# A change to a kernel

A Trainium2 kernel in Tile for eight cores. Each change is traced through the code before it is run; then its result is given, and at the end why.

## The inputs

From the reference program:

~~~python
kernel_name = 'mk_seq_postln_d1_jaxref_r8_5fa99a'
~~~

The reference program's inputs, by name, type and shape, before any split over the cores:

~~~text
L0_attn_x: bfloat16 [8, 512, 128]
L0_attn_W_in: bfloat16 [512, 128]
L0_attn_conv_w: bfloat16 [256, 1, 4]
L0_attn_conv_b: bfloat16 [256]
L0_attn_W_xproj: bfloat16 [33, 256]
L0_attn_W_dt: bfloat16 [256, 1]
L0_attn_b_dt: bfloat16 [256]
L0_attn_A_log: bfloat16 [256, 16]
L0_attn_D: bfloat16 [256]
L0_attn_W_out: bfloat16 [128, 256]
L0_ffn_Wr: bfloat16 [128, 8]
L0_ffn_W1: bfloat16 [8, 128, 512]
L0_ffn_W2: bfloat16 [8, 512, 128]
~~~

## The kernel

This version passes the check below. Lines that stand in the diff are not repeated here, as marked.

~~~python
import concourse.bass as bass
from concourse import mybir
BF = mybir.dt.bfloat16
F32 = mybir.dt.float32
U32 = mybir.dt.uint32
Op = mybir.AluOpType
AF = mybir.ActivationFunctionType
P = 128
T = 512
# ... lines 10 to 25 stand in the diff
    x_in = ins["L0_attn_x"]
    out = outs[0]
    with tc.sbuf_pool(name="const", bufs=1) as cp, tc.sbuf_pool(name="work", bufs=2) as wp, \
            tc.tile_pool(name="dram", bufs=1, space=bass.MemoryType.DRAM) as dp, \
            tc.psum_pool(name="psd", bufs=3) as psd, tc.psum_pool(name="psy", bufs=1) as psy, \
            tc.psum_pool(name="psg", bufs=3) as psg, tc.manual_schedule():
        def gps(name="g"):
            return psg.tile([P, 512], F32, name=name, tag="g")
        def dps(name="d"):
# ... lines 35 to 58 stand in the diff
        V.memset(ones[:], 1.0)
        ident = cp.tile([P, P], BF, name="ident")
        G.affine_select(out=ident[:], in_=ones[:], compare_op=Op.is_equal, fill=0.0, base=0,
                        pattern=[[-1, P]], channel_multiplier=1)
        avg = cp.tile([P, P], BF, name="avg")
        V.memset(avg[:], 1.0 / P)
        iota8 = cp.tile([P, 8], F32, name="iota8")
        G.iota(iota8[:], pattern=[[1, 8]], base=0, channel_multiplier=0, allow_small_or_imprecise_dtypes=True)
        mhalf = cp.tile([P, 1], F32, name="mhalf")
        V.memset(mhalf[:], -0.5)
        xT = cp.tile([P, 3 + T], BF, name="xT")
        V.memset(xT[:, 0:3], 0.0)
        at = {}
        for g in range(4):
# ... lines 73 to 78 stand in the diff
        ps_x = gps("ps_xT")
# ... lines 80 to 131 stand in the diff
        bt = cp.tile([P, NT, NS], BF, name="bt")
        ps_bt = dps("ps_bt")
        for n in range(NT):
            for h in range(2):
                PE.matmul(ps_bt[:, n * NS:(n + 1) * NS], xc[:, h, n * P:(n + 1) * P], wxT[:, h, 1:17],
                          start=(h == 0), stop=(h == 1))
        V.tensor_copy(bt[:], ps_bt[:, :64].rearrange("p (n s) -> p n s", n=NT))
        ct = cp.tile([NS, T], BF, name="ct")
        ps_ct = dps("ps_ct")
# ... lines 141 to 146 stand in the diff
        for n in range(NT):
            c = cp.tile([P, NS, P], BF, name=f"cb{n}")
            SP.dma_start(out=c[:], in_=c_d[n].unsqueeze(0).broadcast_to([P, NS, P]))
            cb.append(c)
        w1 = cp.tile([P, 8, 512], BF, name="w1")
        SP.dma_start(out=w1[:], in_=ins["L0_ffn_W1"].rearrange("e d h -> d e h"))
        w2 = cp.tile([P, 8, 4, P], BF, name="w2")
        SP.dma_start(out=w2[:], in_=ins["L0_ffn_W2"].rearrange("e (p c) d -> p e c d", c=4))
        delta = cp.tile([P, 2, T], F32, name="delta")
        dx = cp.tile([P, 2, T], BF, name="dx")
        dxT = cp.tile([P, NT, 2, P], BF, name="dxT")
        for h in range(2):
            S.activation(delta[:, h, :], ps_dt[:], AF.Softplus, bias=bdt[:, h:h + 1], scale=wdf[:, h:h + 1])
        diagB = cp.tile([P, NT, NS, P], BF, name="diagB")
        def diag_b(n, g):
            s0, s1 = 4 * g, 4 * g + 4
# ... lines 163 to 336 stand in the diff
                PE.matmul(ys[n][:, h, :], dD[:, h, :], xc[:, h, n * P:(n + 1) * P],
# ... lines 338 to 379 stand in the diff
~~~

## The check

Each version is built for the chip and then run in the instruction-level simulator with its race detector on. The run must end, and the outputs must be finite and agree with the reference within bounds. A version can fail by a data race, a semaphore race, a deadlock, NaN or inf, wrong values, a read of memory that it has not written, or a refusal by the build. The simulator fills memory that was never written with NaN and refuses most reads of bytes that still belong to an earlier tile. Tile gives a tile its slot at its first write; tiles of one tag take their slots in the order in which the code first writes them, while other ready work may be reordered; a deadlock over slots is found when the kernel is built. The race detector takes semaphore waits and drains, with what follows from them, as order. Queue order serves between TensorE's matmuls and transposes, except in the row-tile case below; on another engine it does not order a compute instruction's write after an earlier compute instruction's read, whatever the distance. It also counts as data races, when nothing orders them, two engines on one PSUM bank and 32-partition quadrant, reads included; two matmuls from different row tiles of one tiling mode into one bank and quadrant; and two Pool instructions in which different Q7 cores both read or both write the same 16 partitions, the cores being counted from each operand's start partition. A wait on an engine's compute instruction covers its earlier compute instructions. Most reads of SBUF or PSUM bytes last written under another tensor's name are refused, padding included.

## Change 1, to the kernel above

~~~diff
--- before.py
+++ after.py
@@ -10,16 +10,99 @@
 NS = 16
 NT = 4
 EPS = 1e-5
-LAG = 3
-WARM = 20
+LAT = 200.0
+LAT_SAME = 127.0
+WARM = 27
+FILL = (3, 20, 28, 31)
+HC_V = {2, 6, 10, 14, 22, 31}
+X1_S = (True, True, False, False)
+RES_S = (True, True, True, False)
+BPOW = 0.0
 def input_shard_spec():
     return {"L0_attn_x": (("core_a", "core_b", "hbm"), None, None)}
 def bank_order():
-    first = [(0, 0), (1, 0)]
-    for q in range(2, 8):
-        first += [(q - 2, 1), (q, 0)]
-    first += [(6, 1), (7, 1)]
+    first = [(0, 0), (0, 1), (1, 0)]
+    for q in range(2, 6):
+        first += [(q, 0), (q - 1, 1)]
+    first += [(6, 0), (7, 0), (5, 1), (6, 1), (7, 1)]
     return first + [(q, 2) for q in range(8)] + [(q, 3) for q in range(8)]
+class Graph:
+    def __init__(self, pools, free):
+        self.tasks, self.pools, self.free = [], pools, dict(free)
+    def add(self, eng, dur, emit, deps=(), after=(), alloc=None, frees=None, ready=0.0, bias=0.0):
+        self.tasks.append(dict(eng=eng, dur=dur, emit=emit, deps=[d for d in deps if d is not None],
+                               after=[d for d in after if d is not None], alloc=alloc,
+                               frees=list(frees or ()), ready=ready, bias=bias))
+        return len(self.tasks) - 1
+    def order(self):
+        ts = self.tasks
+        n = len(ts)
+        succ = [[] for _ in range(n)]
+        for i, t in enumerate(ts):
+            for d in t["deps"]:
+                succ[d].append((i, LAT_SAME if ts[d]["eng"] == t["eng"] else LAT))
+            for d in t["after"]:
+                succ[d].append((i, 0))
+        level = [0.0] * n
+        deg = [len(x) for x in succ]
+        stack = [i for i in range(n) if not deg[i]]
+        while stack:
+            i = stack.pop()
+            for d in ts[i]["deps"] + ts[i]["after"]:
+                deg[d] -= 1
+                if not deg[d]:
+                    stack.append(d)
+            level[i] = ts[i]["dur"] + max([lat + level[j] for j, lat in succ[i]], default=0)
+        prio = [level[i] + ts[i]["bias"] for i in range(n)]
+        left = [len(t["deps"]) + len(t["after"]) for t in ts]
+        rdy = [t["ready"] for t in ts]
+        avail = {i for i in range(n) if not left[i]}
+        slots = {p: [0.0] * k for p, k in self.pools.items()}
+        start = [None] * n
+        line = {"hc": [i for i in range(n) if ts[i]["alloc"] == "hc"]}
+        while avail:
+            best = None
+            for i in avail:
+                t = ts[i]
+                r = max(rdy[i], self.free[t["eng"]])
+                if t["alloc"]:
+                    if not slots[t["alloc"]] or (t["alloc"] in line and line[t["alloc"]][0] != i):
+                        continue
+                    r = max(r, min(slots[t["alloc"]]))
+                if best is None or r < best:
+                    best = r
+            pick = None
+            for i in avail:
+                t = ts[i]
+                r = max(rdy[i], self.free[t["eng"]])
+                if t["alloc"]:
+                    if not slots[t["alloc"]] or (t["alloc"] in line and line[t["alloc"]][0] != i):
+                        continue
+                    r = max(r, min(slots[t["alloc"]]))
+                if r <= best and (pick is None or (prio[i], -i) > (prio[pick], -pick)):
+                    pick = i
+            t = ts[pick]
+            avail.discard(pick)
+            if t["alloc"]:
+                slots[t["alloc"]].remove(min(slots[t["alloc"]]))
+            start[pick] = best
+            if t["alloc"] in line:
+                line[t["alloc"]].pop(0)
+            end = best + t["dur"]
+            self.free[t["eng"]] = end
+            for p in t["frees"]:
+                slots[p].append(end + LAT)
+            for j, lat in succ[pick]:
+                rdy[j] = max(rdy[j], end + lat)
+                left[j] -= 1
+                if not left[j]:
+                    avail.add(j)
+        assert all(x is not None for x in start)
+        self.start = start
+        return sorted(range(n), key=lambda i: (start[i], i))
+    def emit(self):
+        for i in self.order():
+            self.tasks[i]["emit"]()
 def kernel(tc, ins, outs):
     nc = tc.nc
     V, S, G, PE, SP = nc.vector, nc.scalar, nc.gpsimd, nc.tensor, nc.sync
@@ -35,24 +118,24 @@
             return psd.tile([P, 512], F32, name=name, tag="db")
         x_tok = cp.tile([P, NT, P], BF, name="x_tok")
         SP.dma_start(out=x_tok[:], in_=x_in[0].rearrange("(p n) m -> p n m", n=NT))
+        alog = cp.tile([P, 2, NS], BF, name="alog")
+        S.dma_start(out=alog[:], in_=ins["L0_attn_A_log"].rearrange("(p h) s -> p h s", h=2))
+        cw = cp.tile([P, 2, 4], BF, name="cw")
+        SP.dma_start(out=cw[:], in_=ins["L0_attn_conv_w"].rearrange("(p h) o k -> p h (o k)", h=2))
         w_in = cp.tile([P, 2, 2, P], BF, name="w_in")
         S.dma_start(out=w_in[:], in_=ins["L0_attn_W_in"].rearrange("(z p h) m -> p z h m", z=2, h=2))
-        cw = cp.tile([P, 2, 4], BF, name="cw")
-        SP.dma_start(out=cw[:], in_=ins["L0_attn_conv_w"].rearrange("(p h) o k -> p h (o k)", h=2))
         wx = cp.tile([33, 2 * P], BF, name="wx")
-        S.dma_start(out=wx[:], in_=ins["L0_attn_W_xproj"][:, :])
-        alog = cp.tile([P, 2, NS], BF, name="alog")
-        SP.dma_start(out=alog[:], in_=ins["L0_attn_A_log"].rearrange("(p h) s -> p h s", h=2))
+        SP.dma_start(out=wx[:], in_=ins["L0_attn_W_xproj"][:, :])
         cbias = cp.tile([P, 2], BF, name="cbias")
         SP.dma_start(out=cbias[:], in_=ins["L0_attn_conv_b"].rearrange("(p h) -> p h", h=2))
         wdp = cp.tile([P, 2], BF, name="wdp")
         SP.dma_start(out=wdp[:], in_=ins["L0_attn_W_dt"].rearrange("(p h) o -> p (h o)", h=2))
         bdt = cp.tile([P, 2], BF, name="bdt")
         SP.dma_start(out=bdt[:], in_=ins["L0_attn_b_dt"].rearrange("(p h) -> p h", h=2))
+        wo = cp.tile([P, 2 * P], BF, name="wo")
+        SP.dma_start(out=wo[:], in_=ins["L0_attn_W_out"][:, :])
         dpar = cp.tile([P, 2], BF, name="dpar")
         SP.dma_start(out=dpar[:], in_=ins["L0_attn_D"].rearrange("(p h) -> p h", h=2))
-        wo = cp.tile([P, 2 * P], BF, name="wo")
-        SP.dma_start(out=wo[:], in_=ins["L0_attn_W_out"][:, :])
         wr = cp.tile([P, 8], BF, name="wr")
         SP.dma_start(out=wr[:], in_=ins["L0_ffn_Wr"][:, :])
         ones = cp.tile([P, P], BF, name="ones")
@@ -73,6 +156,8 @@
             for h in range(2):
                 at[h, g] = cp.tile([P, NT, 4, P], F32, name=f"a{h}{g}")
                 V.memset(at[h, g][:].rearrange("p n s t -> p (n s) t")[:, :, 0:1], 0.0)
+        nA = cp.tile([P, 2, NS], F32, name="nA")
+        S.activation(nA[:], alog[:], AF.Exp)
         warm = dps("warm")
         for _ in range(WARM):
             PE.matmul(warm[:, :P], ones[:], ones[:], start=True, stop=True)
@@ -80,52 +165,55 @@
         for n in range(NT):
             PE.matmul(ps_x[:].rearrange("p (t n) -> p n t", n=NT)[:, n, :], x_tok[:, n, :], ident[:],
                       start=True, stop=True)
-        V.tensor_copy(xT[:, 3:259], ps_x[:, :256])
-        S.copy(xT[:, 259:], ps_x[:, 256:])
-        dk = cp.tile([P, 2, 4, P], BF, name="dk")
-        G.affine_select(out=dk[:, 1], in_=cw[:, 1, :].unsqueeze(2).broadcast_to([P, 4, P]),
-                        compare_op=Op.is_equal, fill=0.0, base=0, pattern=[[0, 4], [-1, P]], channel_multiplier=1)
-        V.tensor_tensor(dk[:, 0], ident[:].unsqueeze(1).broadcast_to([P, 4, P]),
-                        cw[:, 0, :].unsqueeze(2).broadcast_to([P, 4, P]), Op.mult)
+        V.tensor_copy(xT[:, 3:], ps_x[:])
         wz = cp.tile([P, 2, P], BF, name="wz")
         ps_w = gps("ps_wz")
         for h in range(2):
             PE.matmul(ps_w[:, h * P:(h + 1) * P], w_in[:, 1, h, :], ident[:], start=True, stop=True)
+        tiny = cp.tile([P, 1], F32, name="tiny")
+        S.activation(tiny[:], mhalf[:], AF.Silu)
         S.copy(wz[:], ps_w[:, :256].rearrange("p (h d) -> p h d", h=2))
+        dk = wp.tile([P, 2, 4, P], BF, name="dk", tag="xm")
         wc = cp.tile([P, 2, 4, P], BF, name="wc")
         pw = [gps("ps_wc0"), dps("ps_wc1")]
         for h in (1, 0):
+            G.affine_select(out=dk[:, h], in_=cw[:, h, :].unsqueeze(2).broadcast_to([P, 4, P]),
+                            compare_op=Op.is_equal, fill=0.0, base=0, pattern=[[0, 4], [-1, P]], channel_multiplier=1)
             for k in range(4):
                 PE.matmul(pw[h][:, k * P:(k + 1) * P], w_in[:, 0, h, :], dk[:, h, k, :], start=True, stop=True)
         S.copy(wc[:, 1], pw[1][:].rearrange("p (k d) -> p k d", k=4))
         V.tensor_copy(wc[:, 0], pw[0][:].rearrange("p (k d) -> p k d", k=4))
-        nA = cp.tile([P, 2, NS], F32, name="nA")
-        S.activation(nA[:], alog[:], AF.Exp)
         xc = cp.tile([P, 2, T], BF, name="xc")
         sz = cp.tile([P, 2, T], BF, name="sz")
-        pz = [dps("ps_z0"), dps("ps_z1")]
+        pz = [gps("ps_z0"), gps("ps_z1")]
         for h in range(2):
             PE.matmul(pz[h][:], wz[:, h, :], xT[:, 3:], start=True, stop=True)
-        pc = [gps("ps_cv0"), gps("ps_cv1")]
+        pc = [gps("ps_cv0"), dps("ps_cv1")]
         for h in (1, 0):
             for k in range(4):
                 PE.matmul(pc[h][:], wc[:, h, k, :], xT[:, k:k + T], start=(k == 0), stop=(k == 3))
+        S.activation(sz[:, 0, :], pz[0][:], AF.Silu)
+        S.activation(sz[:, 1, :], pz[1][:], AF.Silu)
+        for h in (1, 0):
+            S.activation(xc[:, h, :], pc[h][:], AF.Silu, bias=cbias[:, h:h + 1])
+        V.tensor_scalar(nA[:], nA[:], -1.0, None, Op.mult)
         wxT = cp.tile([P, 2, 33], BF, name="wxT")
         wdt = cp.tile([P, 2, P], BF, name="wdt")
-        ps_wx = gps("ps_wx")
+        ps_wx = dps("ps_wx")
         wxv = wx[:].rearrange("j (d h) -> j h d", h=2)
         for h in range(2):
             PE.matmul(ps_wx[:, h * 33:(h + 1) * 33], wxv[:, h, :], ident[:33, :33], start=True, stop=True)
             PE.matmul(ps_wx[:, 128 + h * P:128 + (h + 1) * P], wxv[0:1, h, :], ones[0:1, :], start=True, stop=True)
+        V.tensor_copy(wdt[:], ps_wx[:, 128:384].rearrange("p (h d) -> p h d", h=2))
         V.tensor_copy(wxT[:], ps_wx[:, :66].rearrange("p (h d) -> p h d", h=2))
-        V.tensor_copy(wdt[:], ps_wx[:, 128:384].rearrange("p (h d) -> p h d", h=2))
         wdf = cp.tile([P, 2], F32, name="wdf")
         V.tensor_copy(wdf[:], wdp[:])
-        V.tensor_scalar(nA[:], nA[:], -1.0, None, Op.mult)
-        for h in range(2):
-            S.activation(sz[:, h, :], pz[h][:], AF.Silu)
-        for h in (1, 0):
-            S.activation(xc[:, h, :], pc[h][:], AF.Silu, bias=cbias[:, h:h + 1])
+        dD = cp.tile([P, 2, P], BF, name="dD")
+        idr = cp.tile([P, P + 8], BF, name="idr")
+        woT = cp.tile([P, 2, P + 8], BF, name="woT")
+        V.tensor_copy(idr[:, :P], ident[:])
+        for h in range(2):
+            V.tensor_scalar(dD[:, h, :], ident[:], dpar[:, h:h + 1], None, Op.mult)
         ps_dt = gps("ps_dt")
         for h in (1, 0):
             PE.matmul(ps_dt[:], wdt[:, h, :], xc[:, h, :], start=(h == 1), stop=(h == 0))
@@ -141,6 +229,14 @@
         for h in range(2):
             PE.matmul(ps_ct[:NS, :], wxT[:, h, 17:33], xc[:, h, :], start=(h == 0), stop=(h == 1))
         V.tensor_copy(ct[:], ps_ct[:NS, :])
+        ps_wo = gps("ps_wo")
+        wov = wo[:].rearrange("m (d h) -> m h d", h=2)
+        PE.matmul(ps_wo[:, 272:280], avg[:], wr[:], start=True, stop=True)
+        V.tensor_tensor(idr[:, P:], wr[:], ps_wo[:, 272:280], Op.subtract)
+        for h in range(2):
+            PE.matmul(ps_wo[:, h * 136:h * 136 + P], wov[:, h, :], ident[:], start=True, stop=True)
+            PE.matmul(ps_wo[:, h * 136 + P:(h + 1) * 136], wov[:, h, :], idr[:, P:], start=True, stop=True)
+        V.tensor_copy(woT[:], ps_wo[:, :272].rearrange("p (h d) -> p h d", h=2))
         c_d = dp.tile([NT, NS, P], BF, name="c_d")
         SP.dma_start(out=c_d[:].rearrange("n s t -> s n t"), in_=ct[:].rearrange("s (n t) -> s n t", n=NT))
         cb = []
@@ -163,174 +259,68 @@
             G.affine_select(out=diagB[:, n, s0:s1], in_=bt[:, n, s0:s1].unsqueeze(2).broadcast_to([P, 4, P]),
                             compare_op=Op.is_equal, fill=0.0, base=0,
                             pattern=[[0, 4], [-1, P]], channel_multiplier=1)
-        for g in range(2):
-            diag_b(0, g)
-            diag_b(1, g)
-        for n in range(NT):
+        a0 = cp.tile([P, NT, 8, 4], F32, name="a0")
+        res = cp.tile([P, NT, P], BF, name="res")
+        every = [cp.tile([P, 8, P], BF, name=f"every{n}") for n in range(NT)]
+        chs = [None] + [cp.tile([P, 8, 4], BF, name=f"ch{n}") for n in range(1, NT)]
+        y02 = psy.tile([P, 2, 2, P], F32, name="y02", tag="y02")
+        y13 = psy.tile([P, 2, 2, P], F32, name="y13", tag="y13")
+        ys = [y02[:, 0], y13[:, 0], y02[:, 1], y02[:, 0]]
+        pys = [y13[:, 1, n % 2, :] for n in range(NT)]
+        hts, dbs, hcs, dxps = {}, {}, {}, {}
+        st8 = [dict() for _ in range(NT)]
+        order = bank_order()
+        pos = {b: i for i, b in enumerate(order)}
+        gr = Graph(dict(g=3, db=3, hc=6), dict(V=20200.0, S=21290.0, G=18250.0, PE=20200.0, SP=0.0))
+        DX = 20000.0
+        def small(d, key, cols=1, dt=F32):
+            t = d[key] = wp.tile([P, cols], dt, name=key, tag=key, bufs=3 if cols > 8 else 4)
+            return t
+        def f_dx(n):
             t0 = n * P
             V.tensor_tensor(dx[:, :, t0:t0 + P], delta[:, :, t0:t0 + P], xc[:, :, t0:t0 + P], Op.mult)
-            ps = (gps if n % 2 else dps)("ps_dxT")
+        def f_dxt(n):
+            t0 = n * P
+            ps = dxps[n] = gps("ps_dxT")
             for h in range(2):
                 PE.matmul(ps[:, h * P:(h + 1) * P], dx[:, h, t0:t0 + P], ident[:], start=True, stop=True)
-            V.tensor_copy(dxT[:, n], ps[:, :256].rearrange("p (h d) -> p h d", h=2))
-        a0 = cp.tile([P, NT, 8, 4], F32, name="a0")
-        def exps(q, lo, hi):
+        def f_dxc(n):
+            V.tensor_copy(dxT[:, n], dxps[n][:, :256].rearrange("p (h d) -> p h d", h=2))
+        def f_a0(h):
+            G.tensor_tensor(a0[:].rearrange("p n (g h) s -> p n h g s", h=2)[:, :, h],
+                            delta[:, h, :].rearrange("p (n t) -> p n t", n=NT)[:, :, 0:1].unsqueeze(3).broadcast_to([P, NT, 4, 4]),
+                            nA[:, h, :].rearrange("p (g s) -> p g s", g=4).unsqueeze(1).broadcast_to([P, NT, 4, 4]), Op.mult)
+        def f_exps(q, lo, hi):
             h, g = q % 2, q // 2
             dv = delta[:, h, :].rearrange("p (n t) -> p n t", n=NT)[:, lo:hi, 1:]
             for s in range(4):
                 S.activation(at[h, g][:, lo:hi, s, 1:], dv, AF.Exp, scale=nA[:, h, 4 * g + s:4 * g + s + 1])
-        res = cp.tile([P, NT, P], BF, name="res")
-        every = [cp.tile([P, 8, P], BF, name=f"every{n}") for n in range(NT)]
-        hts = {}
-        chs = [None] + [cp.tile([P, 8, 4], BF, name=f"ch{n}") for n in range(1, NT)]
-        y02 = psy.tile([P, 2, 2, P], F32, name="y02", tag="y02")
-        y13 = psy.tile([P, 2, 2, P], F32, name="y13", tag="y13")
-        ys = [y02[:, 0], y13[:, 0], y02[:, 1], y13[:, 1]]
-        dD = cp.tile([P, 2, P], BF, name="dD")
-        idr = cp.tile([P, P + 8], BF, name="idr")
-        woT = cp.tile([P, 2, P + 8], BF, name="woT")
-        order = bank_order()
-        last = {n: max(i for i, b in enumerate(order) if b[1] == n) for n in range(NT)}
-        bg = {}
-        def at_step(k, f, *a):
-            bg.setdefault(k, []).append((f, a))
-        def epi_weights():
-            V.tensor_copy(idr[:, :P], ident[:])
-            ps = gps("ps_wo")
-            wov = wo[:].rearrange("m (d h) -> m h d", h=2)
-            PE.matmul(ps[:, 272:280], avg[:], wr[:], start=True, stop=True)
-            V.tensor_tensor(idr[:, P:], wr[:], ps[:, 272:280], Op.subtract)
-            for h in range(2):
-                PE.matmul(ps[:, h * 136:h * 136 + P], wov[:, h, :], ident[:], start=True, stop=True)
-                PE.matmul(ps[:, h * 136 + P:(h + 1) * 136], wov[:, h, :], idr[:, P:], start=True, stop=True)
-            V.tensor_copy(woT[:], ps[:, :272].rearrange("p (h d) -> p h d", h=2))
-        def rstd(src):
-            st = wp.tile([P, 6], F32, name="st", tag="st")
-            V.bn_stats(st[:], src)
-            mv = wp.tile([P, 2], F32, name="mv", tag="mv", bufs=4)
-            V.bn_aggr(mv[:], st[:])
-            ve = wp.tile([P, 1], F32, name="ve", tag="ve")
-            V.tensor_scalar(ve[:], mv[:, 1:2], EPS, None, Op.add)
-            rs = wp.tile([P, 1], F32, name="rs", tag="rs", bufs=4)
-            G.tensor_tensor(rs[:], ve[:], mhalf[:], Op.pow)
-            return mv, rs
-        st8 = [dict() for _ in range(NT)]
-        def e_gate(n):
-            d = st8[n]
-            t0 = n * P
-            yg = wp.tile([P, 2, P], BF, name="yg", tag="yg")
-            V.tensor_tensor(yg[:], ys[n], sz[:, :, t0:t0 + P], Op.mult)
-            r1 = d["r1"] = gps("r1")
-            PE.matmul(r1[:, :136], xT[:, 3 + t0:3 + t0 + P], idr[:], start=True, stop=False)
-            for h in range(2):
-                PE.matmul(r1[:, :136], yg[:, h, :], woT[:, h, :], start=False, stop=(h == 1))
-        def e_stats(n):
-            d = st8[n]
-            r1 = d["r1"]
-            lg = wp.tile([P, 8], F32, name="lg", tag="lg")
-            V.tensor_copy(lg[:], r1[:, P:136])
-            d["ln"] = rstd(r1[:, :P])
-            m8 = d["m8"] = wp.tile([P, 8], F32, name="m8", tag="m8")
-            V.max(m8[:], lg[:])
-            i8 = wp.tile([P, 8], U32, name="i8", tag="i8")
-            V.max_index(i8[:], m8[:], lg[:])
-            i0 = wp.tile([P, 1], F32, name="i0", tag="i0")
-            V.tensor_copy(i0[:], i8[:, 0:1])
-            oh = wp.tile([P, 8], BF, name="oh", tag="oh")
-            V.tensor_scalar(oh[:], iota8[:], i0[:], None, Op.is_equal)
-            dm = d["dm"] = wp.tile([P, 8, P], BF, name="dm", tag="dm")
-            G.affine_select(out=dm[:], in_=oh[:].unsqueeze(2).broadcast_to([P, 8, P]),
-                            compare_op=Op.is_equal, fill=0.0, base=0,
-                            pattern=[[0, 8], [-1, P]], channel_multiplier=1)
-        def e_norm(n):
-            d = st8[n]
-            mv, rs = d["ln"]
-            x1 = d["x1"] = wp.tile([P, P], BF, name="x1", tag="x1", bufs=3)
-            V.tensor_scalar(x1[:], d["r1"][:, :P], mv[:, 0:1], rs[:], Op.subtract, Op.mult)
-            df = wp.tile([P, 1], F32, name="df", tag="df")
-            V.tensor_scalar(df[:], d["m8"][:, 0:1], d["m8"][:, 1:2], rs[:], Op.subtract, Op.mult)
-            th = d["th"] = wp.tile([P, 1], F32, name="th", tag="th", bufs=3)
-            S.activation(th[:], df[:], AF.Tanh, scale=0.5)
-        def e_disp(n):
-            d = st8[n]
-            xm = d["xm"] = wp.tile([P, 8, P], BF, name="xm", tag="xm")
-            for q in range(2):
-                px = gps("px")
-                PE.matmul(px[:], d["x1"][:], d["dm"][:, 4 * q:4 * q + 4, :], start=True, stop=True)
-                S.copy(xm[:, 4 * q:4 * q + 4, :], px[:].rearrange("p (e t) -> p e t", e=4))
-            d["ha"] = wp.tile([P, 32, P], BF, name="ha", tag="ha")
-        def e_up(n, e):
-            d = st8[n]
-            ph = gps("ph")
-            for c in range(4):
-                PE.matmul(ph[:, c * P:(c + 1) * P], w1[:, e].rearrange("p (j c) -> p c j", c=4)[:, c], d["xm"][:, e, :],
-                          start=True, stop=True)
-            S.activation(d["ha"][:, 4 * e:4 * e + 4, :], ph[:].rearrange("p (k t) -> p k t", k=4), AF.Gelu)
-        def e_down(n, e):
-            d = st8[n]
-            if e == 0:
-                d["py"] = gps("py")
-            for c in range(4):
-                PE.matmul(d["py"][:, :P], d["ha"][:, 4 * e + c, :], w2[:, e, c, :],
-                          start=(e == 0 and c == 0), stop=(e == 7 and c == 3))
-        def e_res(n):
-            d = st8[n]
-            wt = wp.tile([P, 1], F32, name="wt", tag="wt")
-            V.tensor_scalar(wt[:], d["th"][:], 0.5, 0.5, Op.mult, Op.add)
-            r2 = d["r2"] = wp.tile([P, P], F32, name="r2", tag="r2")
-            V.scalar_tensor_tensor(r2[:], d["py"][:, :P], wt[:], d["x1"][:], Op.mult, Op.add)
-            d["ln2"] = rstd(r2[:])
-        def e_out(n):
-            d = st8[n]
-            mv, rs = d["ln2"]
-            V.tensor_scalar(res[:, n, :], d["r2"][:], mv[:, 0:1], rs[:], Op.subtract, Op.mult)
-            cc.remote_dma_broadcast_einops(every[n][:], res[:, n], remote_sem=cc.sems[n], repeat="R p f -> S p R f")
-            cc.wait_inc(cc.sems[n], 16, acquire=[every[n][:]])
-            SP.dma_start(out=out[:, n * P:(n + 1) * P, :].rearrange("r p f -> p r f"), in_=every[n][:])
-        def a_firsts():
-            for h in range(2):
-                G.tensor_tensor(a0[:].rearrange("p n (g h) s -> p n h g s", h=2)[:, :, h],
-                                delta[:, h, :].rearrange("p (n t) -> p n t", n=NT)[:, :, 0:1].unsqueeze(3).broadcast_to([P, NT, 4, 4]),
-                                nA[:, h, :].rearrange("p (g s) -> p g s", g=4).unsqueeze(1).broadcast_to([P, NT, 4, 4]), Op.mult)
-            S.activation(a0[:], a0[:], AF.Exp)
-        def carry_batch(n, lo, hi):
-            G.tensor_tensor(chs[n][:, lo:hi].unsqueeze(3), hts[n - 1][:, lo:hi, :, P - 1:P],
-                            a0[:, n, lo:hi].unsqueeze(3), Op.mult)
-        exps(0, 0, 1)
-        at_step(0, exps, 0, 1, NT)
-        at_step(0, a_firsts)
-        for q in range(1, 8):
-            at_step(max(0, 2 * q - 3), exps, q, 0, NT)
-        for i, (n, g) in enumerate([(0, 2), (1, 2), (0, 3), (1, 3)]):
-            at_step(i, diag_b, n, g)
-        for g in range(4):
-            at_step(8 + 2 * g, diag_b, 2, g)
-            at_step(16 + 2 * g, diag_b, 3, g)
-        at_step(3, epi_weights)
-        epi = {n: last[n] + LAG + 1 for n in range(NT)}
-        mm0 = {0: 21, 1: 25, 2: 30, 3: 39}
-        for n in range(NT):
-            k = epi[n]
-            at_step(k, e_gate, n)
-            at_step(k + 1, e_stats, n)
-            at_step(k + 2, e_norm, n)
-            at_step(max(k + 3, mm0[n] - 1), e_disp, n)
-            for e in range(8):
-                at_step(mm0[n] + e // 2, e_up, n, e)
-                at_step(mm0[n] + e // 2 + 1, e_down, n, e)
-            at_step(mm0[n] + 6, e_res, n)
-            at_step(mm0[n] + 7, e_out, n)
-        for n in (2, 3):
-            at_step(last[n - 1] - 3, carry_batch, n, 0, 4)
-            at_step(last[n - 1] + 1, carry_batch, n, 4, 8)
-        dbs = {}
-        hcs = {}
-        def db_main(p):
+        def f_ch(n, lo, hi, eng):
+            eng.tensor_tensor(chs[n][:, lo:hi].unsqueeze(3), hts[n - 1][:, lo:hi, :, P - 1:P],
+                              a0[:, n, lo:hi].unsqueeze(3), Op.mult)
+        def f_db(p, fill):
             q, n = order[p]
             db = dbs[p] = psd.tile([P, 4, P], F32, name="db", tag="db")
+            if fill:
+                PE.matmul(db[:], ident[:], diagB[:, 0, 0:4, :], start=True, stop=True)
             PE.matmul(db[:], dxT[:, n, q % 2, :], diagB[:, n, 4 * (q // 2):4 * (q // 2) + 4, :],
                       start=True, stop=(n == 0))
-        def sigma(p):
+        def f_carry(p):
+            q, n = order[p]
+            PE.matmul(dbs[p][:, :, 0:1], ident[:], chs[n][:, q].unsqueeze(2), start=False, stop=True)
+        def f_scan(p):
+            q, n = order[p]
+            h, g = q % 2, q // 2
+            if n not in hts:
+                hts[n] = wp.tile([P, 8, 4, P], BF, name=f"ht{n}", tag="ht", bufs=3)
+            V.tensor_tensor_scan(hts[n][:, q].rearrange("p s t -> p (s t)"),
+                                 at[h, g][:, n].rearrange("p s t -> p (s t)"),
+                                 dbs[p][:].rearrange("p s t -> p (s t)"), 0.0, Op.mult, Op.add)
+        def f_hc(p, eng):
+            q, n = order[p]
+            hc = hcs[p] = wp.tile([P, 4, P], BF, name="hc", tag="hc", bufs=6)
+            eng.tensor_tensor(hc[:], hts[n][:, q], cb[n][:, 4 * (q // 2):4 * (q // 2) + 4, :], Op.mult)
+        def f_sigma(p):
             q, n = order[p]
             h, g = q % 2, q // 2
             if g == 0:
@@ -338,42 +328,234 @@
                           start=(h == 0), stop=False)
             for s in range(4):
                 PE.matmul(ys[n][:, h, :], ident[:], hcs[p][:, s, :], start=False, stop=(q == 7 and s == 3))
-        def hcmul(p, eng):
-            q, n = order[p]
-            hc = hcs[p] = wp.tile([P, 4, P], BF, name="hc", tag="hc", bufs=7)
-            eng.tensor_tensor(hc[:], hts[n][:, q], cb[n][:, 4 * (q // 2):4 * (q // 2) + 4, :], Op.mult)
-        on_v = {p for p in range(32) if p % 4 == 2} | {31}
+        def f_yg(n):
+            yg = st8[n]["yg"] = wp.tile([P, 2, P], BF, name="yg", tag="yg")
+            V.tensor_tensor(yg[:], ys[n], sz[:, :, n * P:(n + 1) * P], Op.mult)
+        def f_r1(n):
+            r1 = st8[n]["r1"] = gps("r1")
+            PE.matmul(r1[:, :136], xT[:, 3 + n * P:3 + (n + 1) * P], idr[:], start=True, stop=False)
+            for h in range(2):
+                PE.matmul(r1[:, :136], st8[n]["yg"][:, h, :], woT[:, h, :], start=False, stop=(h == 1))
+            st8[n]["rt"] = r1
+        def f_rt(n):
+            rt = small(st8[n], "rt", 136)
+            S.copy(rt[:], st8[n]["r1"][:, :136])
+        def f_bn(n, src, key):
+            V.bn_stats(small(st8[n], key, 6)[:], st8[n][src][:, :P])
+        def f_max(n):
+            V.max(small(st8[n], "m8", 8)[:], st8[n]["rt"][:, P:136])
+        def f_idx(n):
+            V.max_index(small(st8[n], "i8", 8, U32)[:], st8[n]["m8"][:], st8[n]["rt"][:, P:136])
+        def f_aggr(n, key, k):
+            V.bn_aggr(small(st8[n], "mv" + k, 2)[:], st8[n][key][:])
+        def f_ve(n, k):
+            V.tensor_scalar(small(st8[n], "ve" + k)[:], st8[n]["mv" + k][:, 1:2], EPS, None, Op.add)
+        def f_pow(n, k):
+            G.tensor_tensor(small(st8[n], "rs" + k)[:], st8[n]["ve" + k][:], mhalf[:], Op.pow)
+        def f_i0(n):
+            V.tensor_copy(small(st8[n], "i0")[:], st8[n]["i8"][:, 0:1])
+        def f_oh(n):
+            V.tensor_scalar(small(st8[n], "oh" if n < 3 else "ohf", 8, BF if n < 3 else F32)[:], iota8[:],
+                            st8[n]["i0"][:], None, Op.is_equal)
+            st8[n]["oh"] = st8[n]["oh" if n < 3 else "ohf"]
+        def f_dm(n):
+            dm = st8[n]["dm"] = wp.tile([P, 8, P], BF, name="dm", tag="dm")
+            G.affine_select(out=dm[:], in_=st8[n]["oh"][:].unsqueeze(2).broadcast_to([P, 8, P]),
+                            compare_op=Op.is_equal, fill=0.0, base=0,
+                            pattern=[[0, 8], [-1, P]], channel_multiplier=1)
+        def f_nb(n, k):
+            V.tensor_scalar(small(st8[n], "nb" + k)[:], st8[n]["mv" + k][:, 0:1], st8[n]["rs" + k][:], -1.0,
+                            Op.mult, Op.mult)
+        def f_norm(n, src, dst, k, eng):
+            d = st8[n]
+            if eng == "S":
+                S.activation(dst, d[src][:, :P], AF.Identity, bias=d["nb" + k][:], scale=d["rs" + k][:])
+            else:
+                V.tensor_scalar(dst, d[src][:, :P], d["mv" + k][:, 0:1], d["rs" + k][:], Op.subtract, Op.mult)
+        def f_x1(n, eng):
+            x1 = st8[n]["x1"] = wp.tile([P, P], BF, name="x1", tag="x1", bufs=4)
+            f_norm(n, "rt", x1[:], "a", eng)
+        def f_df(n):
+            d = st8[n]
+            V.tensor_scalar(small(d, "df")[:], d["m8"][:, 0:1], d["m8"][:, 1:2], d["rsa"][:], Op.subtract, Op.mult)
+        def f_th(n):
+            S.activation(small(st8[n], "th")[:], st8[n]["df"][:], AF.Tanh, scale=0.5)
+        def f_wt(n):
+            V.tensor_scalar(small(st8[n], "wt")[:], st8[n]["th"][:], 0.5, 0.5, Op.mult, Op.add)
+        def f_px(n, q):
+            px = st8[n][f"px{q}"] = gps("px")
+            PE.matmul(px[:], st8[n]["x1"][:], st8[n]["dm"][:, 4 * q:4 * q + 4, :], start=True, stop=True)
+        def f_xm(n, q):
+            d = st8[n]
+            if "xm" not in d:
+                d["xm"] = wp.tile([P, 8, P], BF, name="xm", tag="xm")
+            S.copy(d["xm"][:, 4 * q:4 * q + 4, :], d[f"px{q}"][:].rearrange("p (e t) -> p e t", e=4))
+        def f_up(n, e):
+            d = st8[n]
+            rhs = d["xm"][:, e, :] if n < 3 else d["x1T"][:]
+            ph = d[f"ph{e}"] = gps("ph") if n < 3 else dps("ph")
+            for c in range(4):
+                PE.matmul(ph[:, c * P:(c + 1) * P], w1[:, e].rearrange("p (j c) -> p c j", c=4)[:, c], rhs,
+                          start=True, stop=True)
+        def f_gelu(n, e):
+            d = st8[n]
+            if "ha" not in d:
+                d["ha"] = wp.tile([P, 32, P], BF, name="ha", tag="ha")
+            S.activation(d["ha"][:, 4 * e:4 * e + 4, :], d[f"ph{e}"][:].rearrange("p (k t) -> p k t", k=4), AF.Gelu)
+        def f_down(n, e):
+            d = st8[n]
+            if n == 3:
+                d[f"pe{e}"] = gps("pe")
+            dst = pys[n] if n < 3 else d[f"pe{e}"][:, :P]
+            for c in range(4):
+                PE.matmul(dst, d["ha"][:, 4 * e + c, :], w2[:, e, c, :],
+                          start=(c == 0 and (n == 3 or e == 0)), stop=(c == 3 and (n == 3 or e == 7)))
+        def f_r2(n):
+            d = st8[n]
+            d["r2"] = wp.tile([P, P], F32, name="r2", tag="r2", bufs=3)
+            V.scalar_tensor_tensor(d["r2"][:], pys[n], d["wt"][:], d["x1"][:], Op.mult, Op.add)
+        def f_ow():
+            d = st8[3]
+            V.tensor_scalar(small(d, "ow", 8)[:], d["oh"][:], d["wt"][:], None, Op.mult)
+        def f_acc(e):
+            d = st8[3]
+            nacc = wp.tile([P, P], F32, name="acc", tag="acc")
+            V.scalar_tensor_tensor(nacc[:], d[f"pe{e}"][:, :P], d["ow"][:, e:e + 1],
+                                   d["x1"][:] if e == 0 else d["r2"][:], Op.mult, Op.add)
+            d["r2"] = nacc
+        def f_keep():
+            keep = dps("keep")
+            for _ in range(12):
+                PE.matmul(keep[:, :P], ones[:], ones[:], start=True, stop=True)
+        def f_pt():
+            pt = st8[3]["pt"] = dps("pt")
+            PE.matmul(pt[:, :P], st8[3]["x1"][:], ident[:], start=True, stop=True)
+        def f_x1T():
+            t = st8[3]["x1T"] = wp.tile([P, P], BF, name="x1T", tag="x1T", bufs=1)
+            V.tensor_copy(t[:], st8[3]["pt"][:, :P])
+        def f_send(n):
+            cc.remote_dma_broadcast_einops(every[n][:], res[:, n], remote_sem=cc.sems[n], repeat="R p f -> S p R f")
+        def f_store(n):
+            cc.wait_inc(cc.sems[n], 16, acquire=[every[n][:]])
+            SP.dma_start(out=out[:, n * P:(n + 1) * P, :].rearrange("r p f -> p r f"), in_=every[n][:])
+        A = gr.add
+        def B(f, *a):
+            return lambda: f(*a)
+        dxc, diag = [], {}
+        for n in range(NT):
+            i = A("V", 335, B(f_dx, n), ready=DX)
+            i = A("PE", 140, B(f_dxt, n), [i], alloc="g")
+            dxc.append(A("V", 331, B(f_dxc, n), [i], frees=["g"]))
+        for n in range(NT):
+            for g in range(4):
+                diag[n, g] = A("G", 579, B(diag_b, n, g))
+        az = [A("G", 249, B(f_a0, h), ready=DX) for h in range(2)]
+        ex = {}
+        prev = None
+        def exps(q, lo, hi, dur):
+            nonlocal prev
+            prev = A("S", dur, B(f_exps, q, lo, hi), after=[prev])
+            for n in range(lo, hi):
+                ex[q, n] = prev
+        exps(0, 0, 1, 1172)
+        a0x = prev = A("S", 200, lambda: S.activation(a0[:], a0[:], AF.Exp), az, after=[prev])
+        exps(0, 1, 2, 1172)
+        for q in (1, 2):
+            exps(q, 0, 2, 1592)
+        for q in range(3, 8):
+            exps(q, 0, NT, 2440)
+        for q in range(3):
+            exps(q, 2, NT, 1592)
+        gl = A("S", 1377, lambda: S.activation(tiny[:], mhalf[:], AF.Gelu), after=[prev])
+        scan, hc, sg, chb = {}, {}, {}, {}
+        last = {n: max(i for i, b in enumerate(order) if b[1] == n) for n in range(NT)}
+        tile_end = {}
+        prev_sg = {}
+        ps_ = prev_db = None
+        for p, (q, n) in enumerate(order):
+            fill = FILL[0] <= p < FILL[1] or FILL[2] <= p < FILL[3]
+            need = prev_db = A("PE", 266 * (1 + fill), B(f_db, p, fill), [dxc[n], diag[n, q // 2]], after=[prev_db],
+                               alloc="db")
+            if n:
+                if n == 1:
+                    c = A("V", 73, B(f_ch, n, q, q + 1, V), [scan[pos[q, 0]], a0x])
+                else:
+                    if q % 4 == 0:
+                        chb[n, q // 4] = A("G", 183, B(f_ch, n, q, q + 4, G),
+                                           [scan[pos[k, n - 1]] for k in range(q, q + 4)] + [a0x])
+                    c = chb[n, q // 4]
+                need = A("PE", 10, B(f_carry, p), [c], after=[need])
+            scan[p] = ps_ = A("V", 1116, B(f_scan, p), [need, ex[q, n]], after=[ps_], frees=["db"])
+            on_v = p in HC_V
+            hc[p] = A("V" if on_v else "G", 335 if on_v else 1107, B(f_hc, p, V if on_v else G), [scan[p]],
+                      alloc="hc", ready=25000.0, bias=1e5 * on_v)
+            aft = [prev_sg.get(n)]
+            if q == 0 and n >= 2:
+                aft += [sg[last[0]], sg[last[2]] if n == 3 else None]
+            sg[p] = prev_sg[n] = A("PE", 264 + (66 if q < 2 else 0), B(f_sigma, p), [hc[p]], after=aft, frees=["hc"])
+        prev_dn = sg[last[1]]
+        r2 = None
+        for n in range(NT):
+            i = yg = A("V", 335, B(f_yg, n), [sg[last[n]]])
+            if n in (0, 2):
+                gr.tasks[sg[pos[0, 2 if n == 0 else 3]]]["deps"].append(yg)
+            if n == 1:
+                gr.tasks[dn0]["deps"].append(yg)
+            r1 = A("PE", 210, B(f_r1, n), [i], alloc="g" )
+            rt = A("S", 164, B(f_rt, n), [r1], frees=["g"]) if n < 3 else r1
+            bn = A("V", 202, B(f_bn, n, "rt", "st"), [rt])
+            mx = A("V", 77, B(f_max, n), [rt])
+            ix = A("V", 77, B(f_idx, n), [mx])
+            ag = A("V", 75, B(f_aggr, n, "st", "a"), [bn])
+            ve = A("V", 69, B(f_ve, n, "a"), [ag])
+            pw_ = A("G", 505, B(f_pow, n, "a"), [ve], bias=BPOW)
+            i0 = A("V", 69, B(f_i0, n), [ix])
+            oh = A("V", 133, B(f_oh, n), [i0])
+            if n < 3:
+                dm = A("G", 1033, B(f_dm, n), [oh])
+                if X1_S[n]:
+                    nb = A("V", 130, B(f_nb, n, "a"), [pw_])
+                    x1 = A("S", 387, B(f_x1, n, "S"), [nb], after=[gl])
+                else:
+                    x1 = A("V", 256, B(f_x1, n, "V"), [pw_])
+            else:
+                x1 = A("V", 319, B(f_x1, n, "V"), [pw_], frees=["g"])
+                kp = A("PE", 800, f_keep, after=[r1, prev_db], alloc="db")
+                pt = A("PE", 66, f_pt, [x1], after=[kp], alloc="db", frees=["db"])
+                xt = A("V", 198, f_x1T, [pt], frees=["db"])
+            df = A("V", 190, B(f_df, n), [pw_, mx])
+            th = A("S", 94, B(f_th, n), [df], after=[gl])
+            wt = A("V", 69, B(f_wt, n), [th])
+            if n < 3:
+                xm = []
+                for k in range(2):
+                    i = A("PE", 266, B(f_px, n, k), [x1, dm], alloc="g")
+                    xm.append(A("S", 478, B(f_xm, n, k), [i], frees=["g"], after=[gl]))
+            else:
+                ow = A("V", 133, f_ow, [wt, oh])
+            acc = None
+            for e in range(8):
+                up = A("PE", 270, B(f_up, n, e), [xm[e // 4] if n < 3 else xt], alloc="g" if n < 3 else "db")
+                ge = A("S", 478, B(f_gelu, n, e), [up], frees=["g" if n < 3 else "db"], after=[gl])
+                if n < 3:
+                    prev_dn = A("PE", 270, B(f_down, n, e), [ge, r2 if e == 0 else None], after=[prev_dn])
+                    if n == 0 and e == 0:
+                        dn0 = prev_dn
+                else:
+                    dn = A("PE", 270, B(f_down, n, e), [ge], alloc="g")
+                    acc = A("V", 263, B(f_acc, e), [dn, ow, acc], frees=["g"])
+            if n < 3:
+                acc = r2 = A("V", 263, B(f_r2, n), [prev_dn, wt, x1])
+            i = A("V", 202, B(f_bn, n, "r2", "sr"), [acc])
+            i = A("V", 75, B(f_aggr, n, "sr", "b"), [i])
+            i = A("V", 69, B(f_ve, n, "b"), [i])
+            i = A("G", 505, B(f_pow, n, "b"), [i], bias=BPOW)
+            if RES_S[n]:
+                i = A("V", 130, B(f_nb, n, "b"), [i])
+                i = A("S", 387, lambda n=n: f_norm(n, "r2", res[:, n, :], "b", "S"), [i])
+            else:
+                i = A("V", 256, lambda n=n: f_norm(n, "r2", res[:, n, :], "b", "V"), [i])
+            i = A("G", 130, B(f_send, n), [i])
+            A("SP", 400 if n < 3 else 4600, B(f_store, n), [i])
         with tc.collective(replica_groups=[list(range(8))], shared_outs=[e[:] for e in every], sems=NT) as cc:
-            for h in range(2):
-                V.tensor_scalar(dD[:, h, :], ident[:], dpar[:, h:h + 1], None, Op.mult)
-            for p in range(3):
-                db_main(p)
-            n_steps = 32 + LAG + 30
-            for p in range(n_steps):
-                if 0 <= p - LAG < 32:
-                    sigma(p - LAG)
-                for f, a in bg.get(p, ()):
-                    f(*a)
-                if p + 1 < 32:
-                    q1, n1 = order[p + 1]
-                    if n1:
-                        if n1 == 1:
-                            V.tensor_tensor(chs[1][:, q1].unsqueeze(2), hts[0][:, q1, :, P - 1:P],
-                                            a0[:, 1, q1].unsqueeze(2), Op.mult)
-                        PE.matmul(dbs[p + 1][:, :, 0:1], ident[:], chs[n1][:, q1].unsqueeze(2), start=False, stop=True)
-                if p < 32:
-                    q, n = order[p]
-                    h, g = q % 2, q // 2
-                    if n not in hts:
-                        hts[n] = wp.tile([P, 8, 4, P], BF, name=f"ht{n}", tag="ht", bufs=3)
-                    V.tensor_tensor_scan(hts[n][:, q].rearrange("p s t -> p (s t)"),
-                                         at[h, g][:, n].rearrange("p s t -> p (s t)"),
-                                         dbs[p][:].rearrange("p s t -> p (s t)"), 0.0, Op.mult, Op.add)
-                    if p not in on_v:
-                        hcmul(p, G)
-                if p - 1 in on_v and p < 32:
-                    hcmul(p - 1, V)
-                if p == 31:
-                    hcmul(31, V)
-                if p + 3 < 32:
-                    db_main(p + 3)
+            gr.emit()
~~~

### Trace

1. Inventory, in diff order.
 - Constants, a new `bank_order`, and `Graph`, a build-time list scheduler with slot counters for g=3, db=3, hc=6.
 - DMA order: `alog` moves to the ScalarE queue, `wx` to SP.
 - `nA` Exp moves before the warm-up. `xT` is evacuated by one copy. `dk` moves to `wp` tag `xm`. `tiny` is new.
 - PSUM tags change for z0, z1, cv1, ps_wx. `dD`, `idr`, `woT` are built early, `woT` and the last columns of `idr` through `ps_wo`.
 - `ys[3]` becomes `y02[:, 0]`. `pys` in `y13[:, 1]` holds expert outputs of tiles 0 to 2.
 - Loop bodies become `f_*` tasks. Tile 3 evaluates all experts (`x1T`, `pe`, `acc`, `ow`, `keep`). hc bufs go 7 to 6.

2. Bank order. `first` is (0,0),(0,1),(1,0), then (2,0),(1,1),(3,0),(2,1),(4,0),(3,1),(5,0),(4,1), then (6,0),(7,0),(5,1),(6,1),(7,1): 16 entries, each pair once. last = {0:12, 1:15, 2:23, 3:31}. Each (q,1) follows (q,0), so `scan[pos[q, 0]]` exists when the task is added. For n=2,3 the q values ascend, so `chb[n, q // 4]` is made at q=0 and 4 first.

3. Does the emitted order respect dependencies? A task becomes available only when `left` reaches 0, and `rdy[j]` is at least the predecessor's end. Durations are positive, so sorting by `(start, i)` keeps predecessors first. The two late appends (`sg[pos[0, 2 or 3]]` on yg 0 or 2, and `dn0` on yg 1) precede `order()`, which counts degrees then. yg 1 depends on sg[15], and dn0 is not upstream of that, so there is no cycle.

4. The `line` rule can let hc[p] on VectorE receive a start below hc[p-1]'s on GpSimd. Does that oversubscribe six slots? Its start still includes `min(slots["hc"])`, a time after the freeing sigma. Six holders at most, in emission order as well; Tile takes slots from a free pool.

5. Early PSUM tags. g: xT, wz, wc0, z0, z1, cv0, dt, wo. z0 needs xT's slot, whose copy is emitted earlier; z1 needs wz (`S.copy(wz`), cv0 needs wc0, dt needs z0 (`sz` activation above it), wo needs z1. db: warm, wc1, cv1, wx, bt, ct; wx needs warm, bt needs wc1, ct needs cv1 (`xc`, earlier). No loop.

6. y02 bits. The Trainium skill's PSUM page says a start matmul clears bits for the whole bank in the written quadrants. Sigma (0,2) with `start=(h == 0)` hits the bank of ys[0]. Could it cut ys[0] in mid-accumulation? `aft` has sg[12], the last of tile 0, and the dep has yg 0. For ys[3], on the very columns of ys[0], `aft` has sg[23] and the dep has yg 2; yg 0 is earlier. h=1 finds its bits clear and overwrites. The chain `prev_sg` keeps q=0 before q=1.

7. y13. Down 0 starts in `y13[:, 1, 0]`; `prev_dn = sg[last[1]]` finishes ys[1] first, and dn0 waits for yg 1. Down 1 waits for r2 of tile 0, down 2 for r2 of tile 1; pys[2] reuses pys[0]'s columns after that read. Engine-against-engine accesses within the tensor get Tile's bank dependency.

8. db. With `fill`, the first matmul reads `diagB[:, 0, 0:4]`, which db 0 already needed. The real matmul then starts anew and overwrites. The carry adds to column 0 of each state with start=False; other starts between land in other banks.

9. db and g in tile 3. `kp` allocates without freeing, `pt` frees one and allocates one, `xt` frees one: balanced. `pe` takes g and `acc` returns it; could dn 1 to 3 fill three slots before dn 0? The chain through `acc` gives e=0 the highest level at `up`, `ge` and `dn`, so it goes first. r1 of tile 3 is read by bn, max, index and x1; x1 follows the pow of 505, while the index is ready soon after max.

10. Tags the graph does not count.
 - Small keys: one tile per n, four bufs; rt three for n<3; x1 four; r2 three. No reuse.
 - ht: the scan at p=24 needs ht0 released, last reader on GpSimd hc[12]. Even with all 16 diags first, GpSimd reaches hc[12] near 18250+9264+500+10*1107, about 39k; scan 24 cannot precede 20200+24*1116, about 47k.
 - dm 2 needs px 0 done; px 0 follows `gl`, about 45k by the sum of exps, while tile 2's dm follows scan 23 and its sigmas, above 50k.
 - ha 2 needs down (0,7); the level of tile 0's chain is higher. ha 3 needs down 1, which precedes tile 3's start past 60k. These rest on estimates, not on a coded dependency.
 - xm: dk, xm0, xm1 on dk's slot, xm2 after up 0. `up` reads only halves written by `xm[e // 4]`, so no stale name.

11. Space, 32-byte rounding. const: at 65536, diagB, cb and w1+w2 each 16384, every 8192, delta 4096, xc, sz, wc, dx, dxT 10240, remaining small tiles 10816: 148032. work: ht 24576, ha 16384, dm and xm 8192, hc 6144, yg 1024, x1 1024, x1T 256, r2 1536, acc 1024, rt 1632, nineteen small tags of 4*32 = 2432: 64224. Total 212256 against about 212,800: it fits by about 550 bytes. The narrow margin is the weakest point. PSUM: 3+2+3 = 8 banks.

12. Operands. `f_nb` takes one pointer and an immediate. Identity gives rs*x - mean*rs, the same value as the subtract-multiply. `V.max` and `max_index` on PSUM for n=3 use one PSUM tensor. `f_acc` has one PSUM input, SBUF x1 or acc, and an fp32 scalar `ow`, made from fp32 `ohf`. No GpSimd operand is in PSUM: a0, chs, hc, pow, dm are all SBUF.

13. Tile 3 values. `pt` = x1 transposed, up gives [hidden, token], down [token, d]; the sum over e of onehot*wt*pe plus x1 equals the dispatched form. acc has two bufs: acc e reads e-1 and overwrites e-2, already consumed.

14. a0: both GpSimd writes, then Exp after `az`; every chs write depends on `a0x`. `nA` is negated on VectorE before the graph.

15. Communication: each send follows res n, the store with its wait follows the send, one semaphore and one `every` per n; all cores share one deterministic order.

16. Weighing: no certain fault stands. The riskiest access is sigma (0,3) onto ys[0]'s columns, closed by `aft += [sg[last[0]], sg[last[2]] ...` and the yg deps. Left over are the margin of about 550 bytes and uncounted ha/dm slots. The forecast is a pass.

Verdict before the run: it passes the check (chance of passing: 77 in 100).

### Result

The version passed the check.

## Why change 1 passed

A near version deadlocked:

~~~text
concourse.bass_interp.DeadlockException: Deadlock detected!
Tile rt_797 (needed by I-798, InstTensorCopy from kernel.py::335) is waiting for a slot of tag 'rt' (without tag= or offset=, a tile's tag is its name) of pool 'work' (bufs=2); all of that tag's slots are held by rt_775, rt_787.
If the tiles on a line above must be live at the same time, raise bufs= for their tag or give some of them another tag.
Core 0, ins I-849, InstMax from kernel.py::339 deadlocked waiting for instruction I-798, InstTensorCopy from kernel.py::335 to complete in instruction I-849
[cut]
~~~

From that version to this one (the hunks that bear on the fault; 5 others are left out):

~~~diff
--- before.py
+++ after.py
@@ -167,5 +174,5 @@
         S.activation(tiny[:], mhalf[:], AF.Silu)
         S.copy(wz[:], ps_w[:, :256].rearrange("p (h d) -> p h d", h=2))
-        dk = cp.tile([P, 2, 4, P], BF, name="dk")
+        dk = wp.tile([P, 2, 4, P], BF, name="dk", tag="xm")
         wc = cp.tile([P, 2, 4, P], BF, name="wc")
         pw = [gps("ps_wc0"), dps("ps_wc1")]
@@ -268,5 +275,5 @@
         DX = 20000.0
         def small(d, key, cols=1, dt=F32):
-            t = d[key] = wp.tile([P, cols], dt, name=key, tag=key, bufs=2 if cols > 8 else 3)
+            t = d[key] = wp.tile([P, cols], dt, name=key, tag=key, bufs=3 if cols > 8 else 4)
             return t
         def f_dx(n):
~~~

The easiest place to break was a `work` tag that `Graph` does not count: it tracks only g, db and hc. `f_rt` makes one `rt` tile for each of n = 0, 1, 2, and no edge puts `f_rt(2)` after the last readers of the first two. Those readers include `f_x1`, which for n = 0 and 1 runs on the same ScalarE as the copy.

The line that keeps it right is `bufs=3 if cols > 8 else 4` in `small`: `rt` has 136 columns, so three slots serve three tiles and none is reused.

The near version had `bufs=2 if cols > 8`. Its message says `rt_797` waits while `rt_775, rt_787` hold all slots, and I-849, an InstMax, waits on copy I-798. Likely the copy was emitted ahead of the ScalarE `x1` that would release a slot; the message does not name that reader.

The extra slots had to be paid for. Moving `dk` to `tag="xm"` takes 2048 bytes from `const`; the recount gives 212256 of about 212,800. With `dk` left in `const` and the larger bufs, it would be about 1,500 bytes over (not run).

The deciding rule, that a first write waits for a free slot of its tag, is Tile's, and the message shows it.

On a chip. No chip run of this version is shown, and a pass in the simulator leaves that open.

The trace in hindsight. The forecast was right. Step 10 decided it with "rt three for n<3" and "No reuse", though the last step named sigma (0,3) as the riskiest access, while the slot counts were what a near version broke. The space sum recounts: 148032 plus 64224 is 212256, about 550 bytes under the limit. The exps sum recounts to about 45k for `gl`. Step 10 leaves out `yg`, which also has four tiles on two slots and no edge from `f_r1(0)` to `f_yg(2)`. That reuse, step 10's ht, dm, ha and xm claims and step 9's order of the `pe` tiles rest on estimated times rather than coded edges; the pass settles those for this build, as well as the space margin.

To carry over. When a build-time scheduler reorders tasks in a Tile kernel, count for each pool tag that it does not track the tiles made against `bufs`, and where they exceed it find an edge that puts the reuse after the last reader. Recount the space that the added slots take.
